# Reordering of the vector engine's start-up work: input statistics of the later quarters and the low halves of the biases

A Trainium2 kernel in raw Bass, reviewed for correctness before it was run.

## The reference

~~~python
import numpy as np
import jax
import jax.numpy as jnp
def _softmax(x, axis=-1):
    return jax.nn.softmax(x, axis=axis)
def _gelu(x):
    return jax.nn.gelu(x, approximate=True)
def _silu(x):
    return jax.nn.silu(x)
def _sigmoid(x):
    return jax.nn.sigmoid(x)
def _layernorm(x, axis=-1, eps=1e-05):
    m = jnp.mean(x, axis=axis, keepdims=True)
    v = jnp.var(x, axis=axis, keepdims=True)
    return (x - m) / jnp.sqrt(v + eps)
def _scatter_add(tgt, idx, src, axis=0):
    return tgt.at[idx].add(src)
def _segment_sum(src, seg, n):
    return jax.ops.segment_sum(src, seg, n)
kernel_name = 'mk_adj_ffn_d1_adj_r2_b4e8ac'
def setup_inputs(seed: int=0):
    np.random.seed(seed)
    _w = jnp.asarray
    def _rec_inputs():
        import jax
        import jax.numpy as jnp
        _gk = jax.random.key(seed)
        x = 7.22e-05 + 1 * jax.random.normal(jax.random.fold_in(_gk, 1), (128, 64, 128), jnp.float32)
        _a = jax.random.bernoulli(jax.random.fold_in(_gk, 2), 0.0625, (128, 64, 64))
        _a = jnp.logical_or(_a, jnp.swapaxes(_a, -1, -2))
        _a = jnp.logical_or(_a, jnp.eye(64, dtype=bool))
        _af = _a.astype(jnp.float32)
        _af = _af * jax.random.uniform(jax.random.fold_in(_gk, 3), (128, 64, 64), jnp.float32, 0.05, 1)
        adj = _af
        return (x, adj)
    x, adj = _rec_inputs()
    def _L0_gnn_setup():
        import jax, jax.numpy as jnp
        import numpy as np
        B, K, H = (32, 512, 128)
        LN_EPS = 1e-05
        def layer_norm(x, gamma, beta):
            mu = jnp.mean(x, axis=-1, keepdims=True)
            var = jnp.mean(jnp.square(x - mu), axis=-1, keepdims=True)
            return (x - mu) * jax.lax.rsqrt(var + LN_EPS) * gamma + beta
        key = jax.random.key(seed)
        k1, k2, k3, k4 = jax.random.split(key, 4)
        x = jax.random.normal(k1, (B, K, H), dtype=jnp.float32)
        adj = jax.random.uniform(k2, (B, K, K), dtype=jnp.float32)
        s = 1.0 / np.sqrt(H)
        W_rel = jax.random.normal(k3, (H, H), dtype=jnp.float32) * s
        b_rel = jnp.zeros((H,), dtype=jnp.float32)
        W_root = jax.random.normal(k4, (H, H), dtype=jnp.float32) * s
        ln_gamma = jnp.ones((H,), dtype=jnp.float32)
        ln_beta = jnp.zeros((H,), dtype=jnp.float32)
        return {'x': x, 'adj': adj, 'W_rel': W_rel, 'b_rel': b_rel, 'W_root': W_root, 'ln_gamma': ln_gamma, 'ln_beta': ln_beta}
    _L0_gnn_all = _L0_gnn_setup()
    _L0_gnn_in = {k: v for k, v in _L0_gnn_all.items() if k in ('W_rel', 'b_rel', 'W_root', 'ln_gamma', 'ln_beta')}
    del _L0_gnn_all
    def _L0_ffn_setup():
        import jax, jax.numpy as jnp
        import numpy as np
        B, S, D, H, E, K = (8, 4096, 128, 512, 8, 2)
        key = jax.random.key(seed)
        ks = jax.random.split(key, 7)
        s_in = 1.0 / np.sqrt(D)
        s_hid = 1.0 / np.sqrt(H)
        return {'x': jax.random.normal(ks[0], (B, S, D), dtype=jnp.float32), 'Wg': jax.random.uniform(ks[1], (E, D), jnp.float32, -s_in, s_in), 'bg': jax.random.uniform(ks[2], (E,), jnp.float32, -s_in, s_in), 'W1': jax.random.uniform(ks[3], (E, H, D), jnp.float32, -s_in, s_in), 'b1': jax.random.uniform(ks[4], (E, H), jnp.float32, -s_in, s_in), 'W2': jax.random.uniform(ks[5], (E, D, H), jnp.float32, -s_hid, s_hid), 'b2': jax.random.uniform(ks[6], (E, D), jnp.float32, -s_hid, s_hid)}
    _L0_ffn_all = _L0_ffn_setup()
    _L0_ffn_in = {k: v for k, v in _L0_ffn_all.items() if k in ('Wg', 'bg', 'W1', 'b1', 'W2', 'b2')}
    del _L0_ffn_all
    return {'x': x, 'adj': adj, 'L0_gnn_W_rel': _L0_gnn_in['W_rel'], 'L0_gnn_b_rel': _L0_gnn_in['b_rel'], 'L0_gnn_W_root': _L0_gnn_in['W_root'], 'L0_gnn_ln_gamma': _L0_gnn_in['ln_gamma'], 'L0_gnn_ln_beta': _L0_gnn_in['ln_beta'], 'L0_ffn_Wg': _L0_ffn_in['Wg'], 'L0_ffn_bg': _L0_ffn_in['bg'], 'L0_ffn_W1': _L0_ffn_in['W1'], 'L0_ffn_b1': _L0_ffn_in['b1'], 'L0_ffn_W2': _L0_ffn_in['W2'], 'L0_ffn_b2': _L0_ffn_in['b2']}
def reference(x, adj, L0_gnn_W_rel, L0_gnn_b_rel, L0_gnn_W_root, L0_gnn_ln_gamma, L0_gnn_ln_beta, L0_ffn_Wg, L0_ffn_bg, L0_ffn_W1, L0_ffn_b1, L0_ffn_W2, L0_ffn_b2):
    import jax
    import jax.numpy as jnp
    def _L0_gnn_ref(x, adj, W_rel, b_rel, W_root, ln_gamma, ln_beta):
        import jax, jax.numpy as jnp
        import numpy as np
        B, K, H = (32, 512, 128)
        LN_EPS = 1e-05
        def layer_norm(x, gamma, beta):
            mu = jnp.mean(x, axis=-1, keepdims=True)
            var = jnp.mean(jnp.square(x - mu), axis=-1, keepdims=True)
            return (x - mu) * jax.lax.rsqrt(var + LN_EPS) * gamma + beta
        h = layer_norm(x, ln_gamma, ln_beta)
        agg = jnp.einsum('bij,bjh->bih', adj, h)
        conv = jnp.einsum('bkh,ho->bko', agg, W_rel) + b_rel + jnp.einsum('bkh,ho->bko', h, W_root)
        return x + jax.nn.relu(conv)
    def _L0_ffn_ref(x, Wg, bg, W1, b1, W2, b2):
        import jax, jax.numpy as jnp
        import numpy as np
        B, S, D, H, E, K = (8, 4096, 128, 512, 8, 2)
        gate_scores = jnp.einsum('bsd,ed->bse', x, Wg) + bg
        topk_scores, topk_idx = jax.lax.top_k(gate_scores, K)
        topk_probs = jax.nn.softmax(topk_scores, axis=-1)
        combine = jnp.sum(topk_probs[..., None] * jax.nn.one_hot(topk_idx, E, dtype=x.dtype), axis=-2)
        out = jnp.zeros_like(x)
        for e in range(E):
            h = jax.nn.relu(jnp.einsum('bsd,hd->bsh', x, W1[e]) + b1[e])
            y = jnp.einsum('bsh,dh->bsd', h, W2[e]) + b2[e]
            out = out + combine[..., e:e + 1] * y
        return out
    x = x + _L0_gnn_ref(_layernorm(x, axis=-1), adj, L0_gnn_W_rel, L0_gnn_b_rel, L0_gnn_W_root, L0_gnn_ln_gamma, L0_gnn_ln_beta)
    x = x + _L0_ffn_ref(_layernorm(x, axis=-1), L0_ffn_Wg, L0_ffn_bg, L0_ffn_W1, L0_ffn_b1, L0_ffn_W2, L0_ffn_b2)
    return x
_drawn_inputs = setup_inputs
def setup_inputs(seed=0):
    import zlib
    import numpy as np
    out = dict(_drawn_inputs(seed))
    spreads = {'L0_gnn_b_rel': (0.0, 0.1), 'L0_gnn_ln_gamma': (1.0, 0.2), 'L0_gnn_ln_beta': (0.0, 0.1)}
    factors = {'L0_ffn_bg': 3.538, 'L0_ffn_b1': 8.0, 'L0_ffn_b2': 7.515}
    for name, (base, spread) in spreads.items():
        noise = np.random.default_rng([zlib.crc32(name.encode()), seed]).standard_normal(out[name].shape)
        drawn = base * np.exp(spread * noise) if base else spread * noise
        out[name] = jnp.asarray(drawn.astype(out[name].dtype))
    for name, factor in factors.items():
        out[name] = (out[name] * factor).astype(out[name].dtype)
    return out
~~~

## The kernel before

This version passed the check below.

Parts that the change does not touch are left out, as marked.

~~~python
import concourse.bass as bass
import concourse.mybir as mybir
from contextlib import ExitStack
F32 = mybir.dt.float32
F16 = mybir.dt.float16
I32 = mybir.dt.int32
ACT = mybir.ActivationFunctionType
ALU = mybir.AluOpType
AXX = mybir.AxisListType.X
P = 128
E = 8
HID = 512
C = HID // P
TILES = 64
Q = 4
TQ = TILES // Q
GT = 4
NG = TQ // GT
BW = 2 * P
NB = TQ + E
NR = NB * 2
SB = NB // NG
LB = SB // 2
LW = LB * BW
GW = GT * P
EPS = 1e-5
XS = 4.0
W1S = 32.0
W2S = 64.0
HS = XS * W1S
YS = HS * W2S
NEG = -3.0e38
K_ID, K_ONE, K_BREL, K_BG, K_DESC, K_FIRST, K_GAM, K_BET, K_END = (
    0, 128, 256, 768, 800, 808, 832, 833, 834)
H_ID, H_TRI, H_ONE, H_B1M, H_B2M, H_END = 0, 128, 256, 384, 1408, 1536
def build(nc, x, adj, wrel, wroot, wg, w1, w2, b1, b2, kf, kh, out):
    ctx = ExitStack()
    with ctx:
        def sb(name, shape, dt=F32):
            return ctx.enter_context(nc.sbuf_tensor(name, shape, dt))
        def pb(name, dt=F32):
            return ctx.enter_context(nc.psum_tensor(name, [P, 512], dt))
        def sem(name):
            return ctx.enter_context(nc.semaphore(name))
        rows = [nc.dram_tensor(f"rows{q}", [P * NR, P], F32, kind="Internal").ap() for q in range(Q)]
        yrows = [nc.dram_tensor(f"yrows{q}", [P * NR, P], F32, kind="Internal").ap() for q in range(Q)]
        rows_p = [r.rearrange("(p b) d -> p (b d)", p=P) for r in rows]
        yrows_p = [r.rearrange("(p b) d -> p (b d)", p=P) for r in yrows]
        KF = sb("KF", [P, K_END])
        KH = sb("KH", [P, H_END], F16)
        WREL = sb("WREL", [P, P])
        WROOT = sb("WROOT", [P, P])
        WG = sb("WG", [P, E])
        X = sb("X", [P, TILES * P])
        ADJ = sb("ADJ", [P, NG * GW])
        YG = [sb("YG0", [P, 2 * TQ * P]), sb("YG1", [P, 2 * TQ * P])]
# ... lines 57 to 59 left out
        W2L = sb("W2L", [P, E * HID], F16)
        B1 = sb("B1", [P, E * P], F16)
        B2 = sb("B2", [P, E * P], F16)
        N4 = sb("N4", [P, NG * GW])
        T4 = sb("T4", [P, NG * GW])
        U4 = sb("U4", [P, NG * GW])
        TMP = sb("TMP", [P, GW])
        SCI = sb("SCI", [P, Q * 2 * TQ])
        SHI = sb("SHI", [P, Q * 2 * TQ])
        SC1 = sb("SC1", [P, Q * TQ])
        SCO = sb("SCO", [P, TQ])
        SHO = sb("SHO", [P, TQ])
        ST = sb("ST", [P, TQ * 6])
        MEAN2, MDIF, VARN = sb("MEAN2", [P, TQ]), sb("MDIF", [P, TQ]), sb("VARN", [P, TQ])
        IDLE, IDLA = sb("IDLE", [P, 1]), sb("IDLA", [P, 1])
        RA = sb("RA", [P, 2 * TQ])
        RT = sb("RT", [P, 2 * TQ])
        XHL = sb("XHL", [P, 2 * TQ * 2 * P], F16)
        LG = sb("LG", [P, TQ * E])
        M1 = sb("M1", [P, TQ])
        M2 = sb("M2", [P, TQ])
        KM = sb("KM", [P, TQ])
        EQ = sb("EQ", [P, TQ * E])
        OH = sb("OH", [P, 2 * TQ * E])
        LG2 = sb("LG2", [P, TQ * E])
        DM = sb("DM", [P, TQ])
        EX = sb("EX", [P, TQ])
        DEN = sb("DEN", [P, TQ])
        PR = sb("PR", [P, Q * 2 * TQ])
        MK = sb("MK", [P, E * TQ], F16)
        TOT = sb("TOT", [P, E * TQ])
        SC = sb("SC", [P, E * TQ])
        POS = sb("POS", [P, E * TQ])
        CNT = sb("CNT", [P, E])
        CNI = sb("CNI", [P, E], I32)
        PADI = sb("PADI", [P, E], I32)
        PADF = sb("PADF", [P, E])
        PEND = sb("PEND", [P, E])
        SHF = sb("SHF", [P, E])
        SLF = sb("SLF", [P, 2 * TQ])
        SLI = sb("SLI", [P, 2 * TQ], I32)
        SLA = sb("SLA", [P, 2 * TQ], I32)
        SLB = sb("SLB", [P, 2 * TQ], I32)
        SLC = sb("SLC", [P, 2 * TQ], I32)
        IDX = sb("IDX", [P, Q * 2 * TQ], I32)
        BEF = sb("BEF", [1, NB * (E - 1)])
        BES = sb("BES", [1, NB])
        BEI = sb("BEI", [1, Q * NB], I32)
        XB = sb("XB", [P, 2 * LW])
        XT = sb("XT", [P, 2 * 2 * BW], F16)
        HH = sb("HH", [P, 2 * C * BW], F16)
        HL = sb("HL", [P, 2 * C * BW], F16)
        YB = sb("YB", [P, 2 * LW])
        B1F, B2F, BT = YB[:, 0:E * P], HL[:, :].bitcast(F32), HH[:, :]
        ZERO = XB[:, :]
        PH = [pb("PH0"), pb("PH1")]
        PX = pb("PX")
        PC = pb("PC")
        PY = [pb("PY0"), pb("PY1")]
        PA, PB = pb("PA"), pb("PB")
        BK, BL = [*PH, PX, PC], [PA, PB, *PY]
# ... lines 121 to 125 left out
        zero_out = [sem(f"zero_out{q}") for q in range(Q)]
        scaled, whi_made, wlo_made, bhi_made, bt_made, bias_made, bias_zero = (
            sem("scaled"), sem("whi_made"), sem("wlo_made"), sem("bhi_made"), sem("bt_made"), sem("bias_made"), sem("bias_zero"))
        dve_step = sem("dve_step")
        dve_own = [sem(f"dve_own{n}") for n in range(18)]
# ... lines 131 to 155 left out
        def value(eng, v):
            return v if isinstance(v, int) else eng.snap(v)
        def hi_lo(q, i):
            v = cols(XHL, (q % 2 * TQ + i * GT) * 2 * P, 2 * GW).rearrange("p (t s d) -> p s t d", s=2, d=P)
            return v[:, 0], v[:, 1]
        @block.sync
        def _(sp):
# ... lines 163 to 191 left out
            for q in range(Q):
                def chunk_pair(i, last):
# ... lines 194 to 197 left out
                    for j in range(2):
                        end = (j + 1) * LB - 1
                        if not (last and q == Q - 1):
                            sp.wait_ge(xT_done[end], n + 2)
                            if last:
                                if j == 0:
                                    sp.wait_ge(scattered[q + 1], 2 * TQ * 16)
                                load_rows(q + 1, j, j)
                            else:
                                load_rows(q, 2 * i + 2 + j, j)
                        sp.wait_ge(y_made[end], n + 2)
# ... lines 209 to 218 left out
        def _(pool):
            nc.gpsimd.memset(ADJ[:, :], 0.0).then_inc(adj_zero, 1)
            nc.gpsimd.memset(ZERO, 0.0).then_inc(zero_made, 1)
            nc.gpsimd.memset(B1[:, :], 0.0).then_inc(bias_zero, 1)
            nc.gpsimd.memset(B2[:, :], 0.0).then_inc(bias_zero, 1)
            for n, (w, s) in enumerate(((YG[0], W1S), (YG[1], W2S))):
                pool.wait_ge((w1_in, w2_in)[n], 16)
                nc.gpsimd.tensor_scalar(w[:, :], w[:, :], s, 1.0, ALU.mult, ALU.mult).then_inc(scaled, 1)
            for n, (w, hi, lo) in enumerate(((YG[0], W1H, W1L), (YG[1], W2H, W2L))):
                pool.wait_ge(whi_made, n + 1)
                nc.gpsimd.tensor_tensor(lo[:, :], w[:, :], hi[:, :], ALU.subtract).then_inc(wlo_made, 1)
            def scatter(q):
                pool.wait_ge(slots_made, q + 1)
                pool.wait_ge(xlo_made, (q + 1) * NG)
                pool.wait_ge(zero_out[q], 16)
                for t in range(TQ):
                    for k in range(2):
                        col = (q * 2 + k) * TQ + t
                        src = (q % 2 * TQ + t) * 2 * P
                        nc.gpsimd.indirect_dma_start(
                            rows[q], bass.IndirectOffsetOnAxis(ap=IDX[:, col:col + 1], axis=0),
                            XHL[:, src:src + 2 * P].bitcast(F32), None).then_inc(scattered[q], 16)
            def gather(q):
                for j in range(2):
# ... lines 243 to 245 left out
                for t in range(TQ):
                    for k in range(2):
                        col = (q * 2 + k) * TQ + t
                        dst = (t * 2 + k) * P
                        nc.gpsimd.indirect_dma_start(
                            YG[q % 2][:, dst:dst + P], None, yrows[q],
                            bass.IndirectOffsetOnAxis(ap=IDX[:, col:col + 1], axis=0)).then_inc(gathered[q][t // GT], 16)
            scatter(0)
# ... lines 254 to 264 left out
        def _(dve):
# ... lines 266 to 270 left out
            def settle():
                dve.wait_ge(dve_step, steps[0])
            def once(ins):
                step(ins)
                settle()
            def own(ins):
                ins.then_inc(dve_own[turn[0]], 1)
                dve.wait_ge(dve_own[turn[0]], turn[1])
                turn[0] += 1
            def guess(done, a, r, t):
                done(nc.vector.tensor_scalar(t.bitcast(I32), a.bitcast(I32), 1, None, ALU.logical_shift_right))
                done(nc.vector.tensor_scalar(r.bitcast(I32), t.bitcast(I32), -1.0, float(0x5F3759DF), ALU.mult, ALU.add))
            def newton(done, a, r, t):
                done(nc.vector.tensor_tensor(t, r, r, ALU.mult))
                done(nc.vector.scalar_tensor_tensor(t, t, -0.5, a, ALU.mult, ALU.mult))
                done(nc.vector.scalar_tensor_tensor(r, t, 1.5, r, ALU.add, ALU.mult))
            def rsqrt(done, a, r, t):
                guess(done, a, r, t)
                for _ in range(3):
                    newton(done, a, r, t)
            def moments(done, n):
                half = ST[:, 0:6 * n].rearrange("p (k s) -> p s k", s=6)
                nc.vector.tensor_tensor(MEAN2[:, 0:n], half[:, 1], half[:, 4], ALU.add)
                nc.vector.tensor_tensor(VARN[:, 0:n], half[:, 2], half[:, 5], ALU.add)
                done(nc.vector.tensor_tensor(MDIF[:, 0:n], half[:, 1], half[:, 4], ALU.subtract))
                done(nc.vector.tensor_tensor(MDIF[:, 0:n], MDIF[:, 0:n], MDIF[:, 0:n], ALU.mult))
                done(nc.vector.scalar_tensor_tensor(VARN[:, 0:n], MDIF[:, 0:n], P / 4.0, VARN[:, 0:n], ALU.mult, ALU.add))
            def scales_in(q):
                dve.wait_ge(x_in[q], 16)
                for t in range(TQ):
                    ins = nc.vector.bn_stats(ST[:, 6 * t:6 * t + 6], X[:, (q * TQ + t) * P:(q * TQ + t + 1) * P])
                once(ins)
                moments(once, TQ)
                nc.vector.tensor_scalar(RA[:, 0:TQ], VARN[:, :], 1.0 / P, EPS, ALU.mult, ALU.add)
                once(nc.vector.tensor_scalar(RA[:, TQ:2 * TQ], VARN[:, :], (1.0 + EPS) / P, EPS * EPS, ALU.mult, ALU.add))
                at = q * 2 * TQ
                rsqrt(once, RA[:, :], SCI[:, at:at + 2 * TQ], RT[:, :])
                nc.vector.tensor_scalar(SC1[:, q * TQ:(q + 1) * TQ], SCI[:, at:at + TQ], 1.0, None, ALU.add)
                for n in range(2):
                    ins = nc.vector.scalar_tensor_tensor(SHI[:, at + n * TQ:at + (n + 1) * TQ], MEAN2[:, :], -0.5,
                                                         SCI[:, at + n * TQ:at + (n + 1) * TQ], ALU.mult, ALU.mult)
                ins.then_inc(stats_made, 1)
                dve.wait_ge(stats_made, q + 1)
            def norm_in(q, k):
                for t in range(GT * k, GT * k + GT):
                    at = (q * 2 + 1) * TQ + t
                    ins = nc.vector.tensor_scalar(N4[:, t * P:(t + 1) * P], X[:, (q * TQ + t) * P:(q * TQ + t + 1) * P],
                                                  SCI[:, at:at + 1], SHI[:, at:at + 1], ALU.mult, ALU.add)
                ins.then_inc(h0_made, 1)
            def plus_norm(q, i):
                for k in range(GT):
                    xv = cols(X, (q * NG + i) * GW + k * P, P)
                    ins = nc.vector.tensor_scalar(xv, xv, cols(SC1, q * TQ + i * GT + k, 1),
                                                  cols(SHI, q * 2 * TQ + i * GT + k, 1), ALU.mult, ALU.add)
                ins.then_inc(sum_made, 1)
            def residual(done, q, i, bank, ready, summed):
                dve.wait_ge(conv_done, ready)
                done(nc.vector.tensor_tensor(TMP[:, :], bank[:, :], KF[:, K_BREL:K_BREL + GW], ALU.add))
                dve.wait_ge(sum_made, summed)
                xv = cols(X, (q * NG + i) * GW, GW)
                done(nc.vector.scalar_tensor_tensor(xv, TMP[:, :], 0.0, xv, ALU.max, ALU.add))
# ... lines 332 to 336 left out
            def variance_out(done, n):
                done(nc.vector.tensor_scalar(RA[:, 0:n], VARN[:, 0:n], 1.0 / P, EPS, ALU.mult, ALU.add))
            def shift_out(n):
                return nc.vector.scalar_tensor_tensor(SHO[:, 0:n], MEAN2[:, 0:n], -0.5, SCO[:, 0:n], ALU.mult, ALU.mult)
            def scales_out(done, n):
                variance_out(done, n)
                rsqrt(done, RA[:, 0:n], SCO[:, 0:n], RT[:, 0:n])
                done(shift_out(n))
            def norm_out(q, i, at):
                for k in range(at, at + GT):
                    ins = nc.vector.tensor_scalar(N4[:, k * P:(k + 1) * P], cols(X, (q * NG + i) * GW + (k - at) * P, P),
                                                  SCO[:, k:k + 1], SHO[:, k:k + 1], ALU.mult, ALU.add)
                ins.then_inc(xn_made, 1)
            def split_low(q, i, at, ready):
                dve.wait_ge(xhi_made, ready)
                hi, lo = hi_lo(q, i)
                nc.vector.scalar_tensor_tensor(lo, N4[:, at * P:at * P + GW].rearrange("p (t d) -> p t d", d=P), XS, hi,
                                               ALU.mult, ALU.subtract).then_inc(xlo_made, 1)
            def scores(i, bank, there):
                dve.wait_ge(score_done, there)
                nc.vector.tensor_tensor(cols(LG, i * (GT * E), GT * E), bank[:, 0:GT * E], KF[:, K_BG:K_BG + GT * E],
                                        ALU.add).then_inc(score_made, 1)
            def te(ap):
                return ap.rearrange("p (t e) -> p t e", e=E)
            def per_tile(t):
                return t[:, :].unsqueeze(2).to_broadcast([P, TQ, E])
            ohs = [OH[:, k * TQ * E:(k + 1) * TQ * E] for k in range(2)]
            def one_hot(src, m, k):
                desc = KF[:, K_DESC:K_DESC + E].unsqueeze(1).to_broadcast([P, TQ, E])
                step(nc.vector.tensor_reduce(m[:, :], te(src[:, :]), AXX, ALU.max)); settle()
                step(nc.vector.tensor_tensor(te(EQ[:, :]), te(src[:, :]), per_tile(m), ALU.is_equal)); settle()
                step(nc.vector.tensor_tensor(te(EQ[:, :]), te(EQ[:, :]), desc, ALU.mult)); settle()
                step(nc.vector.tensor_reduce(KM[:, :], te(EQ[:, :]), AXX, ALU.max)); settle()
                step(nc.vector.tensor_tensor(te(ohs[k]), te(EQ[:, :]), per_tile(KM), ALU.is_equal)); settle()
            def route_first(q):
                dve.wait_ge(score_made, (q + 1) * NG + 1)
                one_hot(LG, M1, 0)
            def route_second(q):
                step(nc.vector.scalar_tensor_tensor(LG2[:, :], ohs[0], NEG, LG[:, :], ALU.mult, ALU.add)); settle()
                one_hot(LG2, M2, 1)
                nc.vector.tensor_tensor(MK[:, :].rearrange("p (e t) -> p t e", t=TQ), te(ohs[0]), te(ohs[1]),
                                        ALU.add).then_inc(mask_made, 1)
                nc.vector.tensor_tensor(DM[:, :], M2[:, :], M1[:, :], ALU.subtract).then_inc(gap_made, 1)
            def et(t):
                return t[:, :].rearrange("p (e t) -> p e t", t=TQ)
            def route_slots(q):
                dve.wait_ge(rank_done, q + 1)
                step(nc.vector.tensor_copy(TOT[:, :], PC[:, E * TQ:2 * E * TQ])); settle()
                step(nc.vector.tensor_tensor_scan(SC[:, :], KF[:, K_ONE:K_ONE + E * TQ], TOT[:, :], 0.0, ALU.mult, ALU.add))
                step(nc.vector.tensor_reduce(CNT[:, :], et(TOT), AXX, ALU.add)); settle()
                step(nc.vector.tensor_tensor(POS[:, :], SC[:, :], TOT[:, :], ALU.subtract))
                step(nc.vector.tensor_scalar(CNI[:, :], CNT[:, :], float(BW - 1), None, ALU.add)); settle()
                step(nc.vector.tensor_tensor(POS[:, :], POS[:, :], PC[:, 0:E * TQ], ALU.add))
                step(nc.vector.tensor_scalar(PADI[:, :], CNI[:, :], 8, 8, ALU.logical_shift_right, ALU.logical_shift_left)); settle()
                step(nc.vector.tensor_copy(PADF[:, :], PADI[:, :])); settle()
                step(nc.vector.tensor_tensor_scan(PEND[:, :], KF[:, K_ONE:K_ONE + E], PADF[:, :], 0.0, ALU.mult, ALU.add)); settle()
                step(nc.vector.tensor_tensor(SHF[:, :], PEND[:, :], PADF[:, :], ALU.subtract)); settle()
                step(nc.vector.tensor_tensor(SHF[:, :], SHF[:, :], CNT[:, :], ALU.add)); settle()
                step(nc.vector.tensor_tensor(SHF[:, :], SHF[:, :], et(SC)[:, :, TQ - 1], ALU.subtract)); settle()
                nc.vector.tensor_tensor(et(POS), et(POS), SHF[:, :].unsqueeze(2).to_broadcast([P, E, TQ]), ALU.add).then_inc(rank_used, 1)
            def route_rows(q):
                dve.wait_ge(rank_used, q + 1)
                for k in range(2):
                    step(nc.vector.tensor_tensor(te(EQ[:, :]), te(ohs[k]), POS[:, :].rearrange("p (e t) -> p t e", t=TQ), ALU.mult)); settle()
                    step(nc.vector.tensor_reduce(SLF[:, k * TQ:(k + 1) * TQ], te(EQ[:, :]), AXX, ALU.add)); settle()
                step(nc.vector.tensor_copy(SLI[:, :], SLF[:, :])); settle()
                step(nc.vector.tensor_scalar(SLA[:, :], SLI[:, :], P - 1, None, ALU.bitwise_and))
                step(nc.vector.tensor_scalar(SLB[:, :], SLI[:, :], 7, None, ALU.logical_shift_right)); settle()
                nc.vector.scalar_tensor_tensor(IDX[:, q * 2 * TQ:(q + 1) * 2 * TQ], SLA[:, :], float(NR), SLB[:, :],
                                               ALU.mult, ALU.add).then_inc(slots_made, 1)
            def route_blocks(q):
                step(nc.vector.tensor_tensor(BEF[:, :].rearrange("p (b e) -> p b e", e=E - 1),
                                             KF[0:1, K_FIRST:K_FIRST + NB].unsqueeze(2).to_broadcast([1, NB, E - 1]),
                                             PEND[0:1, 0:E - 1].unsqueeze(1).to_broadcast([1, NB, E - 1]), ALU.is_ge)); settle()
                step(nc.vector.tensor_reduce(BES[:, :], BEF[:, :].rearrange("p (b e) -> p b e", e=E - 1), AXX, ALU.add)); settle()
                nc.vector.tensor_scalar(BEI[:, q * NB:(q + 1) * NB], BES[:, :], float(P), None, ALU.mult).then_inc(experts_made, 1)
                p1 = PR[:, q * 2 * TQ:q * 2 * TQ + TQ]
                dve.wait_ge(ex_made, q + 1)
                step(nc.vector.tensor_scalar(DEN[:, :], EX[:, :], 1.0, None, ALU.add)); settle()
                step(nc.vector.reciprocal(p1, DEN[:, :])); settle()
                step(nc.vector.tensor_tensor(PR[:, q * 2 * TQ + TQ:(q + 1) * 2 * TQ], EX[:, :], p1, ALU.mult)); settle()
            def xT_copy(j, ready, free):
                dve.wait_ge(xT_done[j], ready)
                dve.wait_ge(hb_done[j - 2], free)
                nc.vector.tensor_copy(XT[:, j % 2 * 2 * BW:(j % 2 + 1) * 2 * BW], PX[:, 0:BW].bitcast(F16)).then_inc(xT_made[j], 1)
            def low_half(j, h, ready):
                dve.wait_ge((hia_made, hib_made)[h][j], ready)
                at = (j % 2 * 2 + h) * 2 * BW
                nc.vector.scalar_tensor_tensor(HL[:, at:at + 2 * BW], PH[h][:, :], 0.0, HH[:, at:at + 2 * BW],
                                               ALU.max, ALU.subtract).then_inc((loa_made, lob_made)[h][j], 1)
            def combine(q, i, e):
                if e:
                    dve.wait_ge(dve_sum, q * NG + i + 1)
                for k in range(GT):
                    xv = cols(X, (q * NG + i) * GW + k * P, P)
                    y = cols(YG[q % 2], (i * GT + k) * 2 * P + e * P, P)
                    ins = nc.vector.scalar_tensor_tensor(xv, y, cols(PR, (q * 2 + e) * TQ + i * GT + k, 1), xv, ALU.mult, ALU.add)
                ins.then_inc(combined if e else dve_sum, 1)
            for s in (*xT_made, *loa_made, *lob_made, score_made):
                dve.sem_inc(s, 1)
            dve.wait_ge(const_in, 80)
            def graph_quarter(q):
                for k in range(NG):
                    if q:
                        dve.wait_ge(xnT_done, (q - 1) * NG + k + 2)
                        dve.wait_ge(xhi_made, (q - 1) * NG + k + 2)
                    norm_in(q, k)
                for k in range(NG):
                    plus_norm(q, k)
                for r in (1,) if q == 0 else range(2, Q):
                    scales_in(r)
                for k in range(NG):
                    residual(once, q, k, BK[k], q * NG + k + 2, q * NG + k + 1)
                    stats_out(once, q, k, k * GT)
                moments(once, TQ)
                scales_out(once, TQ)
                for k in range(NG):
                    norm_out(q, k, k * GT)
                for k in range(NG):
                    split_low(q, k, k * GT, q * NG + k + 2)
                for k in range(NG):
                    scores(k, BK[k], q * NG + k + 1)
            scales_in(0)
            for q in range(2):
                graph_quarter(q)
                for part in (route_first, route_second, route_slots, route_rows, route_blocks):
                    part(q)
                if q == 0:
                    dve.wait_ge(bt_made, 2)
                    for dst, src, r, s, v in ((B1, B1F, 4, HS, BT[:, 0:E * P]), (B2, B2F, 1, YS / 64.0, BT[:, E * P:2 * E * P])):
                        nc.vector.scalar_tensor_tensor(dst[32:32 + r, :], src[32:32 + r, :], s, v[32:32 + r, :],
                                                       ALU.mult, ALU.subtract).then_inc(bias_made, 1)
            xT_copy(0, 2, 1)
            for q in range(Q):
                graph = q + 2 < Q
                if not graph:
                    for i in range(NG):
                        dve.wait_ge(gathered[q - 2][i], 2 * GT * 16)
                def blocks_pass(i, last=False):
                    n = q * NG + i
                    g = 2 * NG + n
                    free, ready, nxt = value(dve, n + 1), value(dve, n + 2), value(dve, n + 3)
                    early, pieces = [[] for _ in range(SB)], [[] for _ in range(SB)]
                    if graph:
                        gfree, gready = value(dve, g + 1), value(dve, g + 2)
                        turn[:] = 0, value(dve, n + 1)
                        root = RA[:, 0:GT], SCO[:, 0:GT], RT[:, 0:GT]
                        early[2] += [lambda: residual(own, q + 2, i, PA, gready, gfree)]
                        pieces[2] += [lambda: stats_out(own, q + 2, i, 0)]
                        early[3] += [lambda: moments(own, GT), lambda: variance_out(own, GT)]
                        pieces[3] += [lambda: guess(own, *root), lambda: newton(own, *root)]
                        early[4] += [lambda: newton(own, *root), lambda: newton(own, *root),
                                     lambda: shift_out(GT).then_inc(scale_made, 1)]
                        pieces[5] += [lambda: split_low(q + 2, i, 0, gready), lambda: scores(i, PA, gfree)]
                    else:
                        pieces[1] += [lambda: combine(q - 2, i, 0)]
                        pieces[3] += [lambda: combine(q - 2, i, 1)]
                    if isinstance(i, int) and i == 0 and 0 < q < Q - 1:
                        pieces[0].insert(0, lambda: route_first(q + 1))
                        pieces[1].insert(0, lambda: route_second(q + 1))
                        pieces[2] += [lambda: route_slots(q + 1), lambda: route_rows(q + 1)]
                        pieces[4] += [lambda: route_blocks(q + 1)]
                    for j in range(SB):
                        if j + 1 < SB:
                            xT_copy(j + 1, ready, ready if j + 1 >= 2 else free)
                        elif not last:
                            xT_copy(0, nxt, ready)
                        for piece in early[j]:
                            piece()
                        low_half(j, 0, ready)
                        low_half(j, 1, ready)
                        for piece in pieces[j]:
                            piece()
                blocks_pass(0)
                n1 = NG - (q == Q - 1)
                with dve.Fori(1, n1) as i:
                    blocks_pass(i)
                if n1 < NG:
                    blocks_pass(n1, True)
            for q in range(Q - 2, Q):
                for i in range(NG):
                    dve.wait_ge(gathered[q][i], 2 * GT * 16)
                    combine(q, i, 0)
                    combine(q, i, 1)
        @block.scalar
        def _(act):
            for s in (*hia_made, *hib_made, *y_made, xhi_made):
                act.sem_inc(s, 1)
            act.wait_ge(zero_made, 1)
            act.dma_start(YG[0][:, :], w1[:, :]).then_inc(w1_in, 16)
            act.dma_start(X[:, TQ * P:2 * TQ * P], x[:, TQ * P:2 * TQ * P]).then_inc(x_in[1], 16)
            for r in (0, 32):
                act.dma_start(B1F[r:r + 4, :], b1[:, :]).then_inc(b_in, 16)
                act.dma_start(B2F[r:r + 1, :], b2[:, :]).then_inc(b_in, 16)
            for q in range(Q):
                n = NR * P // (2 * LW)
                act.dma_start(rows_p[q].rearrange("p (n c) -> p n c", n=n),
                              ZERO.unsqueeze(1).to_broadcast([P, n, 2 * LW])).then_inc(zero_out[q], 16)
            def h0_make(q, i, free):
                act.wait_ge(xnT_done, free)
                act.wait_ge(xlo_made, value(act, free - 1))
                for k in range(GT):
                    ins = nc.scalar.activation(N4[:, k * P:(k + 1) * P], cols(X, (q * NG + i) * GW + k * P, P), ACT.Identity,
                                               bias=cols(SHI, (q * 2 + 1) * TQ + i * GT + k, 1),
                                               scale=cols(SCI, (q * 2 + 1) * TQ + i * GT + k, 1))
                ins.then_inc(h0_made, 1)
            def plus_norm_between(q, i):
                for k in range(GT):
                    xv = cols(X, (q * NG + i) * GW + k * P, P)
                    ins = nc.scalar.activation(xv, xv, ACT.Identity, bias=cols(SHI, q * 2 * TQ + i * GT + k, 1),
                                               scale=cols(SC1, q * TQ + i * GT + k, 1))
                ins.then_inc(sum_made, 1)
            def norm_out_between(q, i, there):
                act.wait_ge(scale_made, there)
                nc.scalar.copy(IDLA[:, :], SCO[:, 0:1])
                for k in range(GT):
                    ins = nc.scalar.activation(N4[:, k * P:(k + 1) * P], cols(X, (q * NG + i) * GW + k * P, P), ACT.Identity,
                                               bias=SHO[:, k:k + 1], scale=SCO[:, k:k + 1])
                ins.then_inc(xn_made, 1)
            def hT_copy(k, bank, ready):
                act.wait_ge(h0T_done, ready)
                nc.scalar.activation(T4[:, k * GW:(k + 1) * GW], bank[:, :], ACT.Identity, bias=KF[:, K_BET:K_BET + 1],
                                     scale=KF[:, K_GAM:K_GAM + 1]).then_inc(hT_made, 1)
            def u_copy(k, bank, there):
                act.wait_ge(u_done, there)
                nc.scalar.copy(U4[:, k * GW:(k + 1) * GW], bank[:, :]).then_inc(u_made, 1)
            def split_high(q, i, k, there):
                act.wait_ge(xn_made, there)
                nc.scalar.activation(hi_lo(q, i)[0], N4[:, k * GW:(k + 1) * GW].rearrange("p (t d) -> p t d", d=P), ACT.Copy,
                                     scale=XS).then_inc(xhi_made, 1)
            def xnT_copy(k, bank, ready):
                act.wait_ge(xnT_done, ready)
# ... lines 569 to 578 left out
            def y_copy(j, ready, stored):
                act.wait_ge(y_done[j], ready)
                if j % LB == 0:
                    act.wait_ge(y_out[j // LB], stored)
                nc.scalar.mul(YB[:, j * BW:(j + 1) * BW], PY[j % 2][:, 0:BW], 1.0 / YS).then_inc(y_made[j], 1)
            act.wait_ge(const_in, 80)
            for q in range(2):
# ... lines 586 to 597 left out
                if q == 0:
                    act.wait_ge(bias_zero, 2)
                    act.wait_ge(b_in, 64)
                    for dst, src, r, s, v in ((B1, B1F, 4, HS, BT[:, 0:E * P]), (B2, B2F, 1, YS / 64.0, BT[:, E * P:2 * E * P])):
                        nc.scalar.activation(dst[0:r, :], src[0:r, :], ACT.Copy, scale=s).then_inc(bias_made, 1)
                        nc.scalar.activation(v[32:32 + r, :], src[32:32 + r, :], ACT.Copy, scale=s).then_inc(bt_made, 1)
                exp_gap(q)
            act.wait_ge(bias_made, 4)
            act.wait_ge(stats_made, Q)
            for q in range(Q):
# ... lines 608 to 610 left out
                def blocks_pass(i, first=False):
# ... lines 612 to 626 left out
                    for j in range(SB):
                        high_half(j, 0, ready, ready if j >= 2 else free)
                        high_half(j, 1, ready, None)
                        for piece in between[j]:
# ... lines 631 to 642 left out
        def _(pe):
# ... lines 644 to 676 left out
            def rank(q):
                if q > 1:
                    pe.wait_ge(rank_used, q)
                else:
                    pe.wait_ge(score_made, (q + 1) * NG + 1)
                pe.wait_ge(mask_made, q + 1)
                nc.tensor.matmul(PC[:, 0:E * TQ], KH[:, H_TRI:H_TRI + P], MK[:, :], start=True, stop=True)
                nc.tensor.matmul(PC[:, E * TQ:2 * E * TQ], KH[:, H_ONE:H_ONE + P], MK[:, :], start=True, stop=True).then_inc(rank_done, 1)
            def rows_transpose(j, loaded, free):
# ... lines 686 to 689 left out
                for t in range(2):
                    src = XB[:, j * BW + t * P:j * BW + (t + 1) * P].bitcast(F16)
                    for s in range(2):
                        last = nc.tensor.transpose(px[:, s * BW + t * P:s * BW + (t + 1) * P],
                                                   src[:, s * P:(s + 1) * P], ident16)
                last.then_inc(xT_done[j], 1)
            def hidden(j, e, ready, free):
# ... lines 697 to 699 left out
                for h in range(2):
                    ph = PH[h]
                    pe.wait_ge((loa_made, lob_made)[h][j - 1], free)
                    nc.tensor.matmul(ph[:, :], cols(B1, e, P), KH[:, H_B1M + h * 2 * BW:H_B1M + (h + 1) * 2 * BW],
                                     start=True, stop=False, skip_group_check=True)
                    for c in (2 * h, 2 * h + 1):
# ... lines 706 to 709 left out
            def output(j, e, ready, free):
# ... lines 711 to 713 left out
                py = PY[j % 2]
                nc.tensor.matmul(py[:, 0:BW], KH[:, H_B2M:H_B2M + P], cols(B2, e, P).unsqueeze(1).to_broadcast([P, 2, P]),
                                 start=True, stop=False, skip_group_check=True)
                for c in range(C):
                    for w in (W2H, W2L):
                        for t in range(2):
                            at = (j % 2 * C + c) * BW + t * P
                            for h in (HH, HL) if w is W2H else (HH,):
                                last = nc.tensor.matmul(py[:, t * P:(t + 1) * P], h[:, at:at + P], cols(w, e * C + c * P, P),
                                                        start=False, stop=(c == C - 1 and w is W2L), skip_group_check=True)
# ... lines 724 to 742 left out
            pe.wait_ge(wlo_made, 2)
            pe.wait_ge(bias_made, 4)
            rows_transpose(0, 16, 1)
            for q in range(Q):
                graph = q + 2 < Q
                def blocks_pass(i, first=False, last=False):
# ... lines 749 to 762 left out
                    if isinstance(i, int) and i == 0 and 0 < q < Q - 1:
                        pieces[1] += [lambda: rank(q + 1)]
                    before = None if first else expert(n * SB - 1)
                    if isinstance(i, int) and i == 0:
                        pe.wait_ge(experts_made, q + 1)
                    for j in range(SB):
                        if j + 1 < SB:
                            rows_transpose(j + 1, loaded, ready if j + 1 >= 1 else free)
                        elif not last:
                            rows_transpose(0, value(pe, loaded + 16), ready)
                        e = expert(n * SB + j)
                        hidden(j, e, ready, ready if j else free)
                        for piece in between[j]:
                            piece()
                        if before is not None:
                            output((j - 1) % SB, before, ready if j else free, ready if j >= 3 else free)
                        before = e
                        for piece in pieces[j]:
# ... lines 781 to 788 left out
def kernel(**inputs):
# ... lines 790 to 797 left out
    kf = c(np.concatenate([
        np.eye(P, dtype=f32), np.ones((P, P), f32),
        np.broadcast_to(np.tile(a["L0_gnn_b_rel"], GT), (P, GW)),
        np.broadcast_to(np.tile(a["L0_ffn_bg"], GT), (P, GT * E)),
# ... lines 802 to 822 left out
    aps = {n: nc.dram_tensor("in_" + n, v.shape, mybir.dt.from_np(v.dtype), kind="ExternalInput").ap()
           for n, v in arrays.items()}
    out = nc.dram_tensor("out", (P, TILES * P), F32, kind="ExternalOutput").ap()
# ... lines 826 to 830 left out
~~~

## The change

The first two graph quarters run before the block loops, and the vector engine has idle time in each while the tensor engine computes the gate scores. The change moves independent work into those gaps. The statistics of quarter 2 are computed in quarter 0 between `split_low` and `scores`, and the low halves of the two biases are made at the same point of quarter 1. Quarter 1 then computes only quarter 3's statistics in the middle, and the routing of quarter 0 leads straight into the next graph quarter.

~~~diff
--- before.py
+++ after.py
@@ -434,18 +434,22 @@
                 ins.then_inc(combined if e else dve_sum, 1)
             for s in (*xT_made, *loa_made, *lob_made, score_made):
                 dve.sem_inc(s, 1)
             dve.wait_ge(const_in, 80)
+            def biases_low():
+                dve.wait_ge(bt_made, 2)
+                for dst, src, r, s, v in ((B1, B1F, 4, HS, BT[:, 0:E * P]), (B2, B2F, 1, YS / 64.0, BT[:, E * P:2 * E * P])):
+                    nc.vector.scalar_tensor_tensor(dst[32:32 + r, :], src[32:32 + r, :], s, v[32:32 + r, :],
+                                                   ALU.mult, ALU.subtract).then_inc(bias_made, 1)
             def graph_quarter(q):
                 for k in range(NG):
                     if q:
                         dve.wait_ge(xnT_done, (q - 1) * NG + k + 2)
                         dve.wait_ge(xhi_made, (q - 1) * NG + k + 2)
                     norm_in(q, k)
                 for k in range(NG):
                     plus_norm(q, k)
-                for r in (1,) if q == 0 else range(2, Q):
-                    scales_in(r)
+                scales_in(2 * q + 1)
                 for k in range(NG):
                     residual(once, q, k, BK[k], q * NG + k + 2, q * NG + k + 1)
                     stats_out(once, q, k, k * GT)
                 moments(once, TQ)
@@ -453,20 +457,19 @@
                 for k in range(NG):
                     norm_out(q, k, k * GT)
                 for k in range(NG):
                     split_low(q, k, k * GT, q * NG + k + 2)
+                if q == 0:
+                    scales_in(2)
+                else:
+                    biases_low()
                 for k in range(NG):
                     scores(k, BK[k], q * NG + k + 1)
             scales_in(0)
             for q in range(2):
                 graph_quarter(q)
                 for part in (route_first, route_second, route_slots, route_rows, route_blocks):
                     part(q)
-                if q == 0:
-                    dve.wait_ge(bt_made, 2)
-                    for dst, src, r, s, v in ((B1, B1F, 4, HS, BT[:, 0:E * P]), (B2, B2F, 1, YS / 64.0, BT[:, E * P:2 * E * P])):
-                        nc.vector.scalar_tensor_tensor(dst[32:32 + r, :], src[32:32 + r, :], s, v[32:32 + r, :],
-                                                       ALU.mult, ALU.subtract).then_inc(bias_made, 1)
             xT_copy(0, 2, 1)
             for q in range(Q):
                 graph = q + 2 < Q
                 if not graph:
~~~

## The check

The check is the build for the chip, then a run in the instruction-level simulator with its race detector on. The run must end, and the outputs must be finite and agree with the reference within bounds. The ways it can end:

A. it passes
B. a data race: two accesses to the same memory (SBUF, PSUM or DRAM) that nothing orders, a PSUM bank conflict among them
C. a semaphore race: a wait that different increments can meet, or an increment or clear that is not ordered with a wait and can change what the wait sees
D. deadlock or hang: instructions wait on each other for ever, whether the build finds the cycle, the simulator stops, or the run times out
E. NaN or inf turns up in an output or on the way
F. wrong values: finite, but they differ from the reference by more than the check allows
G. a read of memory that was never written or still holds another tile's data, or an access out of bounds
H. the build refuses the kernel: no space, an operand or instruction that the hardware rules do not allow, or a check of the builder such as low-precision accumulation
I. the chip stops the program with an error

## The review, before the run

**Order and counts of `stats_made`.** `scales_in(q)` increments once and then waits for `q + 1`. The new call order is `scales_in(0)`, then `2 * q + 1` = 1, then 2 at the end of quarter 0, then 3 in quarter 1. The waits are 1, 2, 3, 4 against exactly those increments. The scalar engine's `act.wait_ge(stats_made, Q)` still needs 4, and it guards the reads of `SCI`, `SHI` and `SC1` for quarters 2 and 3.

**Scratch shared by `scales_in(2)` and the output statistics of quarter 0.** Both use `ST`, `MEAN2`, `MDIF`, `VARN`, `RA` and `RT`.
- In its new place, `scales_in(2)` follows `moments(once, TQ)` and `scales_out(once, TQ)`.
- `moments` reads `ST` and settles after that. `variance_out`, every Newton step and `done(shift_out(n))` settle too, so the last reads of `VARN`, `RA`, `RT` and `MEAN2` are complete.
- `norm_out` reads only `X`, `SCO` and `SHO`, which `scales_in` does not write. `split_low` needs only `N4` and the high halves.
- `scales_in(3)` reuses the same scratch after `dve.wait_ge(stats_made, 3)`, which covers the last `MEAN2` read. Quarter 1's `stats_out` comes later still, as before.

**Result columns.** `SCI` and `SHI` are written at columns 64 to 95 for r = 2, and `SC1` at 32 to 47. Nothing in quarters 0 or 1 reads these.

**Input of `scales_in(2)`.** It waits for `x_in[2]`, now before quarter 0's `scores`. This is the place that deserves the least trust, because that load is in sync-engine lines not shown. A hang needs the load to sit behind a wait on quarter 0's scores or on work that follows them, such as quarter 1's graph work. `X` has its own columns for every quarter, so the load needs no freed buffer. If it queues behind the second `ADJ` load, that should wait only for quarter 0's aggregation, which finishes before `residual`.

**Bias buffers.** `B1F` lies in `YB`, `B2F` in `HL` and `BT` in `HH`, so making the low halves later lengthens those lifetimes.
- `HH` and `YB` are next written by the scalar engine in the block loop, after `act.wait_ge(bias_made, 4)`.
- `HL` is written by `low_half` on the vector engine itself, after `hia_made` or `hib_made` of that loop.
- The tensor engine reads `B1` and `B2` only after `pe.wait_ge(bias_made, 4)`.
- The four increments remain two from the scalar engine and two from the vector engine. `biases_low` runs only in the `else` branch, so it runs once.
- The memsets of `B1` and `B2` and the bias loads reach the vector engine through `bias_zero`, `b_in` and then `bt_made`, unchanged.

**Deadlock around the biases.** `bt_made` is raised in the scalar engine's quarter 0, before `exp_gap(0)`, so it is available when quarter 1 waits. The scalar engine waits for `bias_made` only after both start-up quarters. The tensor engine's wait comes just before its block loop. `biases_low` needs nothing from either of them past that point.

**PSUM.** `scores` now reads `BK[k]` later. Quarter 1's transposes into those banks need `h0_made` from `norm_in(1)`, which follows `scores` on the same engine. `rank(0)` into `PC` waits `score_made` = 5, which is 4 scores plus the initial 1. No new bank overlap appears.

**`N4` and `LG`.** `norm_in(1)` still waits for `xnT_done` and `xhi_made`. Quarter 1's writes to `LG` follow settled reads in `route_first(0)` and `route_second(0)`.

**Operand rules and numerics.** Every bias operand starts at partition 32, so both SBUF inputs share a quadrant, which the Trainium skill's page "VectorE: DVE Perf Modes" asks for. Formulas, shapes and dtypes are unchanged. The number of `once` steps is the same, and `dve_step` targets stay consistent.

Chances: A 92%, B 2%, C 1%, D 3%, E 0.3%, F 1%, G 0.3%, H 0.3%, I 0.1%.

Forecast: A

## The result

The version passed the check.

## Which parts matter

Each of these was run through the same check:

- the change without its part at lines 446 to 447 (from `for r in (1,) if q == 0 else range(2, Q):`) of the kernel before: passed the check
- the change without its part at lines 464 to 468 (from `if q == 0:`) of the kernel before: passed the check

## Why

**Result.** The version passed, and so did both runs with a part left out. Each of those runs duplicated work instead of dropping it, so they show tolerance of surplus increments and repeated writes. No run shows a failing neighbour.

**`stats_made`.** The calls are now `scales_in(0)`, `scales_in(1)` and `scales_in(2)`, then `scales_in(3)` through `scales_in(2 * q + 1)` in quarter 1. Each call adds one and waits with `dve.wait_ge(stats_made, q + 1)`, so the counts 1, 2, 3, 4 meet the waits exactly. Had `scales_in(2)` been lost, `scales_in(3)` would have waited for 4 after only three increments, and the vector engine would have stopped in its own code (not run).

**Left out: lines 446 to 447.** The old loop then calls `scales_in(2)` and `scales_in(3)` in quarter 1, after quarter 0 has already called `scales_in(2)`. There are five increments, and the second `scales_in(2)` already brings the count to 4. By the count alone, `act.wait_ge(stats_made, Q)` no longer proves that quarter 3's statistics exist.

The run still passed. On the scalar engine `act.wait_ge(bias_made, 4)` stands before that wait. Two of the four increments it needs come from `biases_low()`, which follows `scales_in(3)` in the vector engine's order. The repeated call recomputes the same columns from the same part of `X`.

**Left out: lines 464 to 468.** The low bias halves are then made after quarter 0's routing and again in quarter 1. `bias_made` already reaches 4 in the first round, so its waits do not cover the second. Two other chains can.
- The tensor engine's `rank(1)` waits with `pe.wait_ge(mask_made, q + 1)`. That increment is in `route_second(1)`, after the second `biases_low()` on the vector engine.
- The block loop needs `xT_copy(0, 2, 1)`, which also comes later on the vector engine.

On the scalar engine `exp_gap(1)` should hold in the same way through `gap_made`, but its lines are left out above.

**Shared scratch.** `scales_in(2)` rewrites `ST`, `MEAN2`, `VARN`, `RA` and `RT` after `scales_out(once, TQ)`, whose last step, `done(shift_out(n))`, is settled. `norm_out` reads `X`, `SCO` and `SHO`, none of which `scales_in` writes. Placing the call between `moments` and `scales_out` would have put quarter 2's variance into quarter 0's output scales and given wrong values (not run).

**Bias buffers.** `B1F`, `B2F` and `BT` lie in `YB`, `HL` and `HH` and now live into quarter 1. Apart from the staging of the biases itself, the scalar engine next writes `HH` and `YB` in the block loop, behind `act.wait_ge(bias_made, 4)`. The vector engine writes `HL` itself, later, after its wait on `hia_made` or `hib_made`. The vector engine waits for `bt_made` in quarter 1, while the scalar engine raises it in quarter 0 before `exp_gap(q)`, so the increment does not depend on anything the vector engine does after that wait.

**Not settled.** The load behind `x_in[2]` is in lines left out. The pass shows only that it does not wait on anything after the new call. Whether the idle gap is really filled is not shown either.

## On a chip

The pass says nothing about the time gained. The moved `scales_in(2)` also has groups in which one settled increment covers earlier vector instructions that carry none, as in `moments`; the Trainium skill's page "VectorE: DVE Perf Modes" measured stale same-engine reads only with neither a semaphore nor an instruction between, and this code has one or the other at those places. No chip run is shown.

## The review in hindsight

The review forecast A and was right. The deciding steps were counting `stats_made` through the new call order, 1, 2, 3, 4, and showing that `done(shift_out(n))` is settled before `scales_in(2)` takes the scratch again. The longer life of `B1F`, `B2F` and `BT` was closed by naming the next writer of each buffer and what orders it: the `bias_made` wait for `HH` and `YB`, the wait on `hia_made` or `hib_made` for `HL`. The doubt it kept, the load behind `x_in[2]`, rested on lines that are left out, and it was marked as such. There is no real flaw in the argument.

## What to carry to other kernels

When independent work moves within one engine's program, list the call order again and count each semaphore against its absolute waits. Then find the last settled read of every scratch buffer the moved work shares, and the next writer of every buffer whose life gets longer. A pass does not prove that each count means what its wait assumes: with a call duplicated, `stats_made` reached 4 one call early and the check still passed, with another wait standing in front.
